# A change to a kernel

A Trainium2 kernel in raw Bass. Each change is traced through the code before it is run; then its result is given, and at the end why.

## The inputs

The reference program's inputs, by name, type and shape:

~~~text
x: float32 [6250, 256]
src: int32 [200000]
dst: int32 [200000]
edge_attr_128: float32 [200000, 128]
node_vec1: float32 [6250, 1]
node_vec1_n2: float32 [6250, 1]
L0_gnn_z_in: float32 [512, 256]
L0_gnn_z_out: float32 [512, 256]
L0_gnn_W_cent: float32 [1, 256]
L0_gnn_b_cent: float32 [256]
L0_gnn_W_vor: float32 [1, 256]
L0_gnn_b_vor: float32 [256]
L0_gnn_W_sum: float32 [128, 256]
L0_gnn_b_sum: float32 [256]
L0_mix_Wqkv: float32 [256, 768]
L0_mix_Wout: float32 [256, 256]
L0_mix_gamma: float32 [256]
L0_ffn_attention_mask: float32 [8, 1, 1, 512]
L0_ffn_wr: float32 [256, 1]
L0_ffn_br: float32 [1]
L0_ffn_w1: float32 [256, 1024]
L0_ffn_b1: float32 [1024]
L0_ffn_w2: float32 [1024, 256]
L0_ffn_b2: float32 [256]
L1_gnn_W_l: float32 [256, 256]
L1_gnn_b_l: float32 [256]
L1_gnn_W_r: float32 [256, 256]
L1_gnn_gamma: float32 [256]
L1_gnn_beta: float32 [256]
L1_mix_w_qkv: float32 [256, 768]
L1_mix_b_qkv: float32 [768]
L1_mix_kln_g: float32 [32]
L1_mix_kln_b: float32 [32]
L1_mix_vln_g: float32 [32]
L1_mix_vln_b: float32 [32]
L1_mix_w1: float32 [256, 256]
L1_mix_b1: float32 [256]
L1_mix_w2: float32 [256, 256]
L1_mix_b2: float32 [256]
L1_ffn_gamma: float32 [256]
L1_ffn_beta: float32 [256]
L1_ffn_Wr: float32 [256, 8]
L1_ffn_br: float32 [8]
L1_ffn_W1: float32 [8, 256, 512]
L1_ffn_b1: float32 [8, 512]
L1_ffn_W2: float32 [8, 512, 256]
L1_ffn_b2: float32 [8, 256]
~~~

## The kernel

This version passes the check below. Parts that the changes do not touch are left out, as marked.

~~~python
from contextlib import ExitStack
import concourse.bass as bass
from concourse import mybir
F32 = mybir.dt.float32
BF16 = mybir.dt.bfloat16
I32 = mybir.dt.int32
U32 = mybir.dt.uint32
I16 = mybir.dt.int16
U16 = mybir.dt.uint16
ALU = mybir.AluOpType
ACT = mybir.ActivationFunctionType
AX = mybir.AxisListType.X
# ... lines 13 to 15 left out
Q = 128
EF = E // Q
TAIL = E - Q * EF
EC = -(-(EF + 1) // 32) * 32
EPAD = EC - EF
TS = 256
PAD_KEY = 99999
HI, LOW, ABREAST = 42, 150, 3
# ... lines 24 to 67 left out
    def step(self, ins):
        ins.then_inc(self.sem, 1)
        self.k += 1
        if self.i is None:
            self.base += 1
            self.k = 0
            self.eng.wait_ge(self.sem, self.base)
        else:
            at(self.eng, self.sem, self.i * self.per + (self.base + self.k), self.passed)
def bcast_rows(ap, rows):
    return ap.rearrange("(a d) -> a d", a=1).to_broadcast([rows, ap.shape[0]])
def program(nc, a, out):
# ... lines 80 to 101 left out
    def load_values(eng, table, first, count, top_value, low=0):
        return nc.values_load_multi_w_load_instructions(table[0:1, bass.ds(first, count)], engines=[eng.engine],
                                                        min_val=low, max_val=top_value,
                                                        skip_runtime_bounds_check_because="the tables are clamped where they are made")[1]
    counts_d = nc.dram_tensor("degree_counts", (2, ABREAST, HI * LOW), F32, kind="Internal").ap()
# ... lines 107 to 114 left out
    XT = sbuf(top, "XT", [128, NT * TS])
# ... lines 116 to 119 left out
    iota_f = sbuf(top, "iota_f", [128, 128])
# ... lines 121 to 164 left out
    def sort_dve(dve, ch, tools, hi, width, edges, tab_b, tab_s, first2, signs, base=None):
# ... lines 166 to 168 left out
        def count_block(b, u):
            if not isinstance(b, int) or b >= 2:
                at(dve, block_counted, b - 1, passed["dve"])
            dve.tensor_scalar(mask[:, u * EC:u * EC + hi.shape[1]], hi, iota_f[:, bass.ds(b, 1)], 0.0,
                              ALU.is_equal, ALU.add, accum_out=cnt[:, bass.ds(b, 1)]).then_inc(block_counted, 1)
# ... lines 174 to 191 left out
        ch.step(dve.tensor_scalar(col[0:NT, 1:2], col[0:NT, 0:1], (width - 1) / 2, 1.0 / width, ALU.add, ALU.mult))
        ch.step(dve.tensor_scalar(col[0:NT, 1:2], col[0:NT, 1:2], MAGIC, -MAGIC, ALU.add, ALU.add))
        ch.step(dve.scalar_tensor_tensor(out=col[0:NT, 2:3], in0=col[0:NT, 1:2], scalar=-float(width),
# ... lines 195 to 206 left out
        for q, bank in ((0, 3), (1, 0)):
            ch.step(dve.scalar_tensor_tensor(out=row[0:1, q * h:(q + 1) * h], in0=win_f[0:1, q * h:(q + 1) * h],
                                             scalar=float(width), in1=ps[0:1, bank, 0:h], op0=ALU.mult, op1=ALU.add))
# ... lines 210 to 263 left out
        ch.step(dve.scalar_tensor_tensor(out=pair_code, in0=turn[0:1, :], scalar=float(OF_PLACE), in1=block[0:1, :], op0=ALU.mult, op1=ALU.add))
# ... lines 265 to 283 left out
    def rank_edges(dve, ch, hi, before, mask, rank, pos_f, pos):
        with dve.Fori(0, NT // 2) as i:
            ch.enter(i, 6)
            for u in range(2):
                b = i * 2 + u
                m = mask[:, u * EC:(u + 1) * EC]
                ch.step(dve.tensor_scalar(m, hi[:], iota_f[:, bass.ds(b, 1)], None, ALU.is_equal))
# ... lines 291 to 300 left out
    src_f, dst_f = XT[:, 0 * EC:1 * EC], XT[:, 1 * EC:2 * EC]
    win_f = XT[:, 4 * EC:4 * EC + NW2]
    pos_f = XT[:, 2 * EC:3 * EC]
    s01 = ExitStack()
    pair = sbuf(s01, "pair", [Q, EC * 2], I32)
    pos_src = sbuf(s01, "pos_src", [Q, EC], I32)
# ... lines 307 to 310 left out
    hi_src = sbuf(s01, "hi_src", [Q, EC], BF16)
    hi_dst = sbuf(s01, "hi_dst", [Q, EC], BF16)
    pad_pos = sbuf(s01, "pad_pos", [Q, EPAD])
    above = sbuf(s01, "above", [128, 64])
    with ExitStack() as ctx:
        src_i = sbuf(ctx, "src_i", [Q, EC], I32)
        dst_i = sbuf(ctx, "dst_i", [Q, EC], I32)
        rank = XT[:, 3 * EC:4 * EC]
        mask = sbuf(ctx, "mask", [Q, 2 * EC], BF16)
        signs = sbuf(ctx, "signs", [Q, 2 * EC], BF16)
# ... lines 321 to 372 left out
        def _(pool):
            pool.memset(src_i[:, EF:EC], NT * P).then_inc(pads_set, 1)
            pool.memset(dst_i[:, EF:EC], NT * P).then_inc(pads_set, 1)
# ... lines 376 to 389 left out
        def _(dve):
            ch = chain("dve", dve)
            dve.wait_ge(iotas, 6)
            ch.step(dve.tensor_copy(iota_f[:], free_i[:]))
            ch.step(dve.tensor_copy(small[:, 0:1], part_i[:]))
            ch.step(dve.tensor_scalar(ident[:], iota_f[:], small[:, 0:1], None, ALU.is_equal))
            ch.step(dve.tensor_scalar(lower[:], iota_f[:], small[:, 0:1], None, ALU.is_gt))
# ... lines 397 to 399 left out
            ch.step(dve.tensor_scalar(blockdiag[:], fblk_f[:], small[:, 1:2], None, ALU.is_equal))
            ch.step(dve.tensor_scalar(above[:], iota_f[:, 0:64], -1.0, 0.5, ALU.mult, ALU.add))
# ... lines 402 to 404 left out
            ch.step(dve.tensor_scalar(pos_f[:, EF:EC], pad_pos[:], -float(EA + EB), None, ALU.add))
# ... lines 406 to 424 left out
        def _(act):
            act.wait_ge(hi_ready, 1)
            for b in range(SIGN_FROM, NT + 1):
                if b >= SIGN_FROM + 2:
                    act.wait_ge(signs_summed, b - SIGN_FROM - 1)
                act.activation(signs[:, b % 2 * EC:b % 2 * EC + CA], hi_src[:, 0:CA], ACT.Sign, bias=above[:, b:b + 1],
# ... lines 431 to 443 left out
    def XTt(t, k):
        return XT[:, bass.ds(t * TS + k * P, P)]
    ACC = (NT + 1) * P
    acc = XT[:, 0:ACC]
    with s01, ExitStack() as ctx:
# ... lines 449 to 451 left out
        w_qkv = sbuf(ctx, "w_qkv", [128, EC])
# ... lines 453 to 460 left out
        lane_i, lane, z_base = sbuf(ctx, "lane_i", [128, 1], I32), sbuf(ctx, "lane", [128, 1]), sbuf(ctx, "z_base", [128, ZC])
        gamma = sbuf(ctx, "gamma", [P, D])
        KT_STEPS = [(t, m, min(4, NT - t)) for t in range(0, NT, 4) for m in range(2)]
        SLOTS, GROUP = 3, 4 * ABREAST
        LO, STEP = GROUP * LOW, GROUP * (LOW + HI)
        GROUPS = [(c, min(GROUP, EF + 1 - c)) for c in range(0, EF + 1, GROUP)]
        dst_digits = XT[:, 5 * EC:6 * EC].bitcast(BF16)
        digits = ((sbuf(ctx, "src_high", [Q, EC], BF16), sbuf(ctx, "src_low", [Q, EC], BF16)), (dst_digits[:, 0:EC], dst_digits[:, EC:2 * EC]))
        hots = sbuf(ctx, "hots", [Q, SLOTS * STEP], BF16)
        xn = hots[0:P, 0:4 * D].bitcast(F32)
        cv = hots[0:P, 4 * D:12 * D].bitcast(F32)
        deg_out = sbuf(ctx, "deg_out", [P, NT])
        grown, shift, norm_ready = sbuf(ctx, "a_grown", [P, NT]), sbuf(ctx, "a_shift", [P, NT]), sem("norm_ready")
        kmax_t = sbuf(ctx, "kmax_t", [128, 26])
        kmax = sbuf(ctx, "kmax", [128, 2])
        neg_kmax = sbuf(ctx, "neg_kmax", [128, D])
        LAG = 2
        PLACES = LAG + 1
        k_exp = sbuf(ctx, "k_exp", [P, PLACES * D])
        v_one = sbuf(ctx, "v_one", [P, PLACES * 2 * 129])
        q_sb = sbuf(ctx, "q_sb", [P, PLACES * D])
        q_m = sbuf(ctx, "q_m", [P, PLACES * HEADS])
        q_s = sbuf(ctx, "q_s", [P, PLACES * HEADS])
        rsum = sbuf(ctx, "rsum", [128, 2])
        ctxn = sbuf(ctx, "ctxn", [128, 2 * 128])
        ctxt = sbuf(ctx, "ctxt", [128, 2 * 128])
        pqkv = psum(ctx, "pqkv", 4)
        pq, pkv = pqkv[:, 0:2, :], pqkv[:, 2:4, :]
        dst_tools = (None, sbuf(ctx, "d_cnt", [Q, NT]), sbuf(ctx, "d_tot", [Q, NT]),
                     sbuf(ctx, "d_first", [Q, NT]), sbuf(ctx, "d_col", [64, 8]), sbuf(ctx, "d_col_i", [64, 2], I32),
                     XT[:, 0:NW2], XT[:, NW2:2 * NW2], win_f, pqkv, sem("d_counted"), sem("d_summed"))
        dst_cum_at = XT[:, 2 * NW2:3 * NW2]
        src_b_tools = dst_tools[:-2] + (sem("b_counted"), sem("b_summed"))
        src_b_sums, src_b_summed = ctxn[:, 0:64], sem("src_b_summed")
        src_c_tools = dst_tools[:-2] + (sem("c_counted"), sem("c_summed"))
        src_c_sums, src_c_summed = ctxt[:, 0:64], sem("src_c_summed")
        split = XT[:, 3 * EC:4 * EC]
        dst_signs = XT[:, 7 * EC:8 * EC].bitcast(BF16)
# ... lines 499 to 505 stand in the diff
        masks = XT[:, 6 * EC:6 * EC + 3 * 512].bitcast(BF16).rearrange("p (m c) -> p m c", m=3)
# ... lines 507 to 512 stand in the diff
        ring_out = [sem(f"ring_out{h}") for h in range(RINGS)]
        keys_put = sem("keys_put")
        pos_dst, dst_mask = w_qkv[:].bitcast(I32), XT[:, 3 * EC:4 * EC].bitcast(BF16)
        dst_rank, dst_pos_f = XT[:, 0:EC], XT[:, EC:2 * EC]
        pair_stage = sbuf(ctx, "pair_stage", [Q, 2 * 8], I32)
        pair_words = sbuf(ctx, "pair_words", [Q, 2 * 16], I32)
        pair_out = [sem("pair_out0"), sem("pair_out1")]
        pairs_out, dst_ranked, dst_rank_steps, pair_steps = (sem(s) for s in ("pairs_out", "dst_ranked", "dst_rank_steps", "pair_steps"))
        rank_step, ranked = sem("rank_step"), sem("ranked")
        onehot_ready, counted_to, counts_kept, counts_turned = (sem(s) for s in ("onehot_ready", "counted_to", "counts_kept", "counts_turned"))
        counts_out, counts_in = sem("counts_out"), sem("counts_in")
        kept, by_tile = hots[:, 0:4 * ABREAST * LOW].bitcast(F32), hots[0:NT, 4 * ABREAST * LOW:4 * ABREAST * (LOW + P)].bitcast(F32)
        xn_ready, xt_ready, xt_stored = sem("xn_ready"), sem("xt_ready"), sem("xt_stored")
        cv_ready, sg_ready = sem("cv_ready"), sem("sg_ready")
        kt_ready, kt_read, kmax_ready, kmax_row, kmax_row_in = (sem(s) for s in ("kt_ready", "kt_read", "kmax_ready", "kmax_row", "kmax_row_in"))
        qkv_ready, kv_stored, qs_ready, qexp_ready, qn_ready, qt_ready, qt_stored, ctx_done = (
            sem(s) for s in ("qkv_ready", "kv_stored", "qs_ready", "qexp_ready", "qn_ready", "qt_ready", "qt_stored", "ctx_done"))
        ctxn_ready, ctxt_ready, ctxt_in, wmix_ready, wmix_in = (sem(s) for s in ("ctxn_ready", "ctxt_ready", "ctxt_in", "wmix_ready", "wmix_in"))
        o_ready, o_read, o_normed, r_raised = (sem(s) for s in ("o_ready", "o_read", "o_normed", "r_raised"))
        RC, A_WINS, A_HOTS, A_PART, A_FROM = R1 * (ED + 1), 8, 4, 9, 106
        a_win_in = [sem(f"a_win_in{s}") for s in range(A_WINS)]
        xt_free, a_hot_ready, a_summed, a_added = (sem(s) for s in ("xt_free", "a_hot_ready", "a_summed", "a_added"))
        def a_win(g):
            o = ACC + g % A_WINS * RC
            return XT[:, o:o + RC]
        def a_hot(g):
            return hots[:].bitcast(F32)[:, g % A_HOTS * R1 * P:(g % A_HOTS + 1) * R1 * P]
        block = ctx.enter_context(nc.Block())
        attr = a["edge_attr_128"][0:Q * EF, :].rearrange("(p c) d -> p c d", c=EF)
        ring4 = ring[:].rearrange("p (h c w) -> p h c w", h=RINGS, c=HC)
        pair_w = pair[:].rearrange("p (c w) -> p c w", w=2)
        @block.sync
        def _(sp):
            def load(n):
                h, count = n % RINGS, min(HC, EF - n * HC)
                if n >= RINGS:
                    sp.wait_ge(ring_out[h], n // RINGS * 16 * HC)
                if count:
                    sp.dma_start(ring4[:, h, 0:count, 0:ED], attr[:, n * HC:n * HC + count, :]).then_inc(ring_in[h], 16)
# ... lines 552 to 574 left out
        def _(pool):
# ... lines 576 to 578 left out
            def scatter_pairs_all(pool):
# ... lines 580 to 592 left out
                with pool.Fori(1, EC // 16) as i:
                    pair_ch.base -= 2
                    pair_ch.enter(i, 2)
                    scatter_pairs(i)
                    pair_ch.base += 2
                    pair_ch.leave(EC // 16 - 1)
                for h in range(2):
                    pool.wait_ge(pair_out[h], 128 * (EC // 16))
            def put_keys(n):
                h, count = n % RINGS, min(HC, EF + 1 - n * HC)
                two_loads = n == UNITS - 1 and count > 1
                pool.wait_ge(ring_in[h], 16 * (n // RINGS + 1 + two_loads))
                pool.tensor_copy(ring4[:, h, 0:count, ED], pair_w[:, n * HC:n * HC + count, 0]).then_inc(keys_put, 1)
            pool.wait_ge(ranked, 1)
            put_keys(0)
            for n in range(UNITS):
                if n + 1 < UNITS:
                    put_keys(n + 1)
                pool.wait_ge(keys_put, n + 1)
                for c in range(n * HC, min((n + 1) * HC, EF + 1)):
                    for k in range(1, len(CHUNKS)):
                        if c == CHUNKS[k][0]:
                            pool.wait_ge(ranked, k + 1)
                    pool.indirect_dma_start(rows_a_d if c < CA else rows_b_d if c < CB else rows_c_d, bass.IndirectOffsetOnAxis(ap=pos_src[:, c:c + 1].bitcast(U32), axis=0),
                                            ring4[:, n % RINGS, c - n * HC, :], None).then_inc(ring_out[n % RINGS], 16)
            for h in range(RINGS):
                pool.wait_ge(ring_out[h], 16 * sum(min(HC, EF + 1 - n * HC) for n in range(h, UNITS, RINGS)))
            falls = pool.value_load(unsorted[0:1, 0:1], min_val=0, max_val=E)
            with pool.If(falls != 0):
                scatter_pairs_all(pool)
        @block.vector
        def _(dve):
            ch = chain("dve", dve)
            def split_digits():
                for keys, (high, low) in zip((src_f, dst_f), digits):
                    ch.step(dve.tensor_scalar(split[:], keys, -(LOW - 1) / 2, 1.0 / LOW, ALU.add, ALU.mult))
                    ch.step(dve.tensor_scalar(high[:], split[:], MAGIC, -MAGIC, ALU.add, ALU.add))
                    ch.step(dve.scalar_tensor_tensor(out=low[:], in0=high[:], scalar=-float(LOW), in1=keys, op0=ALU.mult, op1=ALU.add))
            def onehots(high, low, which):
                for t, (c, width) in enumerate(GROUPS):
                    n = t + which * len(GROUPS)
# ... lines 634 to 645 stand in the diff
                at_step = {}
                def scans(b):
                    return pqkv[:, b % 2 * 2:b % 2 * 2 + 2, :].rearrange("p b c -> p (b c)")[:, 0:n]
                def step(kind, b, ins):
                    ins.then_inc(rank_step, 1)
                    rank_steps[0] += 1
                    at_step[kind, b] = rank_steps[0]
                def after(*ops):
                    seen = [at_step[op] for op in ops if op in at_step]
                    if seen:
                        dve.wait_ge(rank_step, max(seen))
                def mask_block(b):
                    after(("place", b - 3))
                    step("mask", b, dve.tensor_scalar(masks[:, b % 3, 0:n], hi_src[:, lo:lo + n], iota_f[:, b:b + 1], None, ALU.is_equal))
                def scan_block(b):
                    after(("mask", b), ("place", b - 2))
                    step("scan", b, dve.tensor_tensor_scan(scans(b), masks[:, b % 3, 0:n], zeros[:, 0:n], first[:, b:b + 1],
                                                           ALU.add, ALU.bypass))
                def place_block(b):
                    after(("scan", b), ("place", b - 1))
                    step("place", b, dve.copy_predicated(out, masks[:, b % 3, 0:n].bitcast(U16), scans(b)))
                dve.wait_ge(rank_step, rank_steps[0])
                if 0 < k < OWN:
                    dve.wait_ge(chunk_summed[k - 1], NT + 1)
                    below = chunk_sums[k - 1]
                    step("counts", k, dve.tensor_tensor(below[:, 0:NT], below[:, 0:NT], below[:, 1:NT + 1], ALU.subtract))
                    after(("counts", k))
                    step("first", k, dve.scalar_tensor_tensor(out=first[:], in0=below[:, 0:NT], scalar=0.5, in1=first[:], op0=ALU.mult, op1=ALU.add))
                    after(("first", k))
                mask_block(0)
                mask_block(1)
                scan_block(0)
                for b in range(NT):
                    if b < NT - 2:
                        mask_block(b + 2)
                    if b < NT - 1:
                        scan_block(b + 1)
                    place_block(b)
                dve.wait_ge(rank_step, rank_steps[0])
                dve.tensor_copy(pos_src[:, lo:lo + n], out).then_inc(ranked, 1)
            rank_steps = [1]
            dve.memset(zeros, 0.0).then_inc(rank_step, 1)
            for k in range(OWN):
                rank_chunk(k, first_src)
            dve.wait_ge(ranked, OWN)
            split_digits()
            for k, tools, cols, width, edges, wins, first, sums, summed in (
                    (OWN, src_b_tools, slice(CA, CB), W1, EB, slice(NWA, NWA + NWB), first_src_b, src_b_sums, src_b_summed),
                    (OWN + 1, src_c_tools, slice(CB, EC), W3, EL, slice(NWA + NWB, NW1), first_src_c, src_c_sums, src_c_summed)):
                sort_dve(dve, ch, tools, hi_src[:, cols], width, edges, win1_b[:, wins], win1_s[:, wins], first,
                         (sums, summed, 0), win1_base[:, wins])
                rank_chunk(k, first)
# ... lines 698 to 705 stand in the diff
            for which in range(2):
                dve.tensor_copy(kept[0:ABREAST * HI, which * ABREAST * LOW:(which + 1) * ABREAST * LOW],
                                pqkv[0:ABREAST * HI, which, 0:ABREAST * LOW]).then_inc(counts_kept, 1)
            dve.wait_ge(counts_in, 32)
            dve.wait_ge(counts_turned, 1)
            for which, deg in ((0, deg_out), (1, deg_in)):
                ch.step(dve.tensor_copy(deg[:], ptr[0:P, which, 0:NT]))
            ch.step(dve.tensor_scalar(z_idx[0:P, :], deg_out[:], float(MAX_DEGREE - 1), None, ALU.min))
            by_target = by_tile[:, ABREAST * P:2 * ABREAST * P]
            ch.step(dve.tensor_tensor(deg_row[:], by_target[:, 0:P], by_target[:, P:2 * P], ALU.add))
            ch.step(dve.tensor_tensor(deg_row[:], deg_row[:], by_target[:, 2 * P:3 * P], ALU.add))
            ch.step(dve.tensor_scalar(deg_row[:], deg_row[:], float(MAX_DEGREE - 1), None, ALU.min))
            dve.wait_ge(lanes, 1)
            ch.step(dve.tensor_copy(lane[:], lane_i[:]))
            dve.tensor_scalar(z_base[:], iota_f[:, 0:ZC], 128.0, None, ALU.mult).then_inc(lanes, 1)
            layer_stats(dve, ch, Rt)
            dve.wait_ge(weights_in, 128)
            ch.step(dve.tensor_tensor(shift[:], mean[:], rstd[:], ALU.mult))
            ch.step(dve.tensor_scalar(shift[:], shift[:], -1.0, None, ALU.mult))
            dve.tensor_scalar(grown[:], rstd[:], 1.0, None, ALU.add).then_inc(norm_ready, 1)
            dve.wait_ge(norm_ready, 1)
            def add_terms(t, u):
                c = cv[:, u * 2 * D:(u + 1) * 2 * D]
                dve.wait_ge(sg_ready, t + 1)
                dve.wait_ge(xn_ready, t + 1)
                ch.step(dve.scalar_tensor_tensor(out=Rt(t), in0=Rt(t), scalar=grown[:, t:t + 1], in1=c[:, 0:D], op0=ALU.mult, op1=ALU.add))
                ch.step(dve.scalar_tensor_tensor(out=Rt(t), in0=c[:, D:2 * D], scalar=shift[:, t:t + 1], in1=Rt(t), op0=ALU.add, op1=ALU.add))
            def terms(t, u, i):
                if later(t):
                    add_terms(t - 2, u)
                for k in range(2):
                    ins = dve.scalar_tensor_tensor(out=cv[:, (2 * u + k) * D:(2 * u + k + 1) * D], in0=wcv[:, 2 * k * D:(2 * k + 1) * D],
                                                   scalar=nvec[:, bass.ds(t + k * NT, 1)], in1=wcv[:, (2 * k + 1) * D:(2 * k + 2) * D],
                                                   op0=ALU.mult, op1=ALU.add)
                ins.then_inc(cv_ready, 1)
            each_tile(terms)
            add_terms(NT - 2, 0)
            add_terms(NT - 1, 1)
            for n, (g, m, width) in enumerate(KT_STEPS):
                dve.wait_ge(kt_ready, n + 1)
                dve.tensor_reduce(kmax_t[:, n:n + 1], pqkv[:, n % 4, 0:width * P], AX.X, ALU.max).then_inc(kt_read, 1)
# ... lines 747 to 750 left out
            dve.tensor_scalar(neg_kmax[0:1, :], pctx[0:1, 0, 0:D], -1.0, None, ALU.mult).then_inc(kmax_row_in, 1)
# ... lines 752 to 755 left out
            def q_below_max(t):
# ... lines 757 to 762 left out
                dve.tensor_tensor(s3, q3, qm.unsqueeze(2).to_broadcast([P, HEADS, HD]), ALU.subtract).then_inc(qs_ready, 1)
            def q_share(t):
# ... lines 765 to 768 left out
                dve.tensor_tensor(s3, s3, qs.unsqueeze(2).to_broadcast([P, HEADS, HD]), ALU.mult).then_inc(qn_ready, 1)
# ... lines 770 to 775 left out
            for m in range(2):
                ch.step(dve.reciprocal(rsum[:, m:m + 1], pctx[:, 0, 129 * m + 128:129 * m + 129]))
                ch.step(dve.tensor_scalar(ctxn[:, m * 128:(m + 1) * 128], pctx[:, 0, 129 * m:129 * m + 128], rsum[:, m:m + 1], None, ALU.mult))
                dve.tensor_tensor(ctxn[:, m * 128:(m + 1) * 128], ctxn[:, m * 128:(m + 1) * 128], blockdiag[:], ALU.mult).then_inc(ctxn_ready, 1)
            dve.wait_ge(ctxt_ready, 2)
            for m in range(2):
                dve.tensor_copy(ctxt[:, m * 128:(m + 1) * 128], ptr[:, m, 0:128]).then_inc(ctxt_in, 1)
# ... lines 783 to 786 left out
            def out_stats(t, u, i):
                at(dve, o_read, t + 1, passed["dve"])
                dve.bn_stats(stats[:, bass.ds(t * 6, 6)], XT[0:P, bass.ds(t * TS, D)]).then_inc(stats_done, 1)
# ... lines 790 to 793 left out
            def normed(t):
                o = XT[0:P, t * TS:t * TS + D]
                dve.tensor_scalar(o, o, mean[:, t:t + 1], rstd[:, t:t + 1], ALU.subtract, ALU.mult).then_inc(o_normed, 1)
                dve.scalar_tensor_tensor(out=Rt(t), in0=b_sum[:], scalar=deg_out[:, t:t + 1], in1=Rt(t), op0=ALU.mult, op1=ALU.add).then_inc(r_raised, 1)
            def add_mix(i):
                o, r = (x[0:P, i * WIDE * TS:(i + 1) * WIDE * TS].rearrange("p (w d) -> p w d", w=WIDE) for x in (XT, R))
                dve.wait_ge(o_normed, (i + 1) * WIDE)
                ch.step(dve.tensor_tensor(o, o, gamma[:].unsqueeze(1).to_broadcast([P, WIDE, D]), ALU.mult))
# ... lines 802 to 807 left out
            def add_z(t):
                dve.wait_ge(z_ready, t + 1)
                dve.tensor_tensor(Rt(t), Rt(t), pqkv[0:P, t % 4, 0:D], ALU.add).then_inc(z_added, 1)
            dve.wait_ge(lanes, 2)
            for t in range(NT):
# ... lines 813 to 815 left out
                dve.scalar_tensor_tensor(out=z_hot(t).rearrange("p (c n) -> p c n", c=ZC), in0=ptr[:, t % 2, 0:P].unsqueeze(1).to_broadcast([128, ZC, P]),
                                         scalar=lane[:, 0:1], in1=z_base[:].unsqueeze(2).to_broadcast([128, ZC, P]),
                                         op0=ALU.subtract, op1=ALU.is_equal).then_inc(z_hot_ready, 1)
# ... lines 819 to 822 left out
            with dve.If(falls != 0):
                dst_ch = Chain(dve, dst_rank_steps, passed["dve"])
                dst_ch.step(dve.memset(dst_pos_f[:, 0:EF], 0.0))
                dst_ch.step(dve.tensor_copy(dst_pos_f[:, EF:EC], pad_pos[:]))
# ... lines 827 to 829 left out
            def add_window(g, b):
# ... lines 831 to 836 left out
                dve.tensor_tensor(tile, tile, pqkv[:, g % 4, 0:P], ALU.add).then_inc(a_added, 1)
            blocks = []
            for g in range(NWA + NWB + 2):
                if g < NWA + NWB:
                    dve.wait_ge(a_win_in[g % A_WINS], g // A_WINS * 16 + 16)
                    keys = a_win(g).rearrange("p (r c) -> p r c", r=R1)[:, :, ED]
                    dve.scalar_tensor_tensor(out=a_hot(g).rearrange("p (r n) -> p r n", r=R1),
                                             in0=keys.unsqueeze(2).to_broadcast([128, R1, P]), scalar=win1_base[:, g:g + 1],
                                             in1=iota_f[:, 0:P].unsqueeze(1).to_broadcast([128, R1, P]),
                                             op0=ALU.subtract, op1=ALU.is_equal).then_inc(a_hot_ready, 1)
# ... lines 847 to 851 left out
        def _(act):
            for (lo, end), sums, summed in zip(CHUNKS, chunk_sums, chunk_summed):
                for b in range(NT + 1):
                    if b >= 2:
                        act.wait_ge(summed, b - 1)
                    act.activation(dst_signs[:, b % 2 * EC:b % 2 * EC + end - lo], hi_src[:, lo:end], ACT.Sign, bias=above[:, b:b + 1],
                                   accum_out=sums[:, b:b + 1]).then_inc(summed, 1)
                act.wait_ge(summed, NT + 1)
            for lo, end, sums, summed in ((CA, CB, src_b_sums, src_b_summed), (CB, EC, src_c_sums, src_c_summed)):
                for b in range(NT + 1):
                    if b >= 2:
                        act.wait_ge(summed, b - 1)
                    act.activation(dst_signs[:, b % 2 * EC:b % 2 * EC + end - lo], hi_src[:, lo:end], ACT.Sign, bias=above[:, b:b + 1],
                                   accum_out=sums[:, b:b + 1]).then_inc(summed, 1)
                act.wait_ge(summed, NT + 1)
            for b in range(NT + 1):
                if b >= 2:
                    act.wait_ge(dst_summed, b - 1)
                act.activation(dst_signs[:, b % 2 * EC:(b % 2 + 1) * EC], hi_dst[:], ACT.Sign, bias=above[:, b:b + 1],
                               accum_out=dst_sums[:, b:b + 1]).then_inc(dst_summed, 1)
            act.wait_ge(counts_kept, 2)
            for which in range(2):
                for v in range(ABREAST):
                    act.dma_start(counts_d[which, v, :].rearrange("(h l) -> h l", l=LOW),
                                  kept[v * HI:(v + 1) * HI, (which * ABREAST + v) * LOW:(which * ABREAST + v + 1) * LOW]).then_inc(counts_out, 16)
            act.wait_ge(counts_out, 16 * 2 * ABREAST)
            for which in range(2):
                act.dma_start(by_tile[:, which * ABREAST * P:(which + 1) * ABREAST * P].rearrange("t (v p) -> t v p", v=ABREAST),
                              counts_d[which, :, 0:N].rearrange("v (t p) -> t v p", p=P)).then_inc(counts_in, 16)
            finish_stats_act(act)
            act.wait_ge(norm_ready, 1)
            def store_xt(t):
                act.wait_ge(xt_ready, t + 1)
                act.copy(XT[:, t * TS:t * TS + 2 * P], ptr[:, t % 2, 0:2 * P]).then_inc(xt_stored, 1)
# ... lines 886 to 896 left out
            def store_qt(t, u):
                at(act, qt_ready, t + 1, passed["act"])
                act.copy(XT[:, bass.ds(t * TS, 2 * P)], ptr[:, u, 0:2 * P]).then_inc(qt_stored, 1)
# ... lines 900 to 906 left out
                         pkv[0:P, t % 2, D:2 * D].rearrange("p (m c) -> p m c", m=2)).then_inc(kv_stored, 1)
                act.wait_ge(qs_ready, t + 1)
                act.activation(q_sb[:, w * D:(w + 1) * D], q_sb[:, w * D:(w + 1) * D], ACT.Exp).then_inc(qexp_ready, 1)
            for t in range(NT):
                exps(t)
                if t >= LAG:
                    store_qt(t - LAG, t % 2)
            for t in range(NT - LAG, NT):
                store_qt(t, t % 2)
            def store_out(t, u, i):
                act.wait_ge(o_ready, t + 1)
                act.copy(XT[0:P, t * TS:t * TS + D], pqkv[0:P, t % 4, 0:D]).then_inc(o_read, 1)
            each_tile(store_out)
            load_rows(act, z_table, a["L0_gnn_z_in"]).then_inc(z_in, 16)
            finish_stats_act(act)
            act.wait_ge(xt_free, 1)
            def scattered(part):
                part = min(part, UNITS - 1)
                act.wait_ge(ring_out[part % RINGS], 16 * sum(min(HC, EF + 1 - n * HC) for n in range(part % RINGS, part + 1, RINGS)))
            def scattered_all(cols):
                for h in range(RINGS):
                    act.wait_ge(ring_out[h], 16 * HC * len(range(h, -(-cols // HC), RINGS)))
            scattered_all(CA)
            for g in range(NWA + NWB):
                if g < NWA and g % A_PART == 0:
                    scattered(A_FROM + g // A_PART)
                if g == NWA:
                    scattered_all(CB)
                n = g if g < NWA else g - NWA
                if n % 8 == 0:
                    starts = load_values(act, win1_s, g, min(8, (NWA if g < NWA else NWA + NWB) - g), EA if g < NWA else EB)
                if g >= A_WINS:
                    act.wait_ge(a_summed, g - A_WINS + 1)
                act.dma_start(a_win(g), (rows_a_d if g < NWA else rows_b_d)[bass.ds(starts[n % 8], W1), :].rearrange("(p r) c -> p (r c)", p=128)).then_inc(a_win_in[g % A_WINS], 16)
        @block.tensor
        def _(pe):
            def count(which):
                for t, (c, width) in enumerate(GROUPS):
                    n = t + which * len(GROUPS)
# ... lines 946 to 953 stand in the diff
            pairs_pe(pe, dst_tools, dst_cum_at)
            count(0)
            count(1)
            pe.wait_ge(counts_in, 32)
            for which in range(2):
                for v in range(ABREAST):
                    mm = pe.matmul(ptr[0:P, which, 0:NT], by_tile[:, (which * ABREAST + v) * P:(which * ABREAST + v + 1) * P], ident[0:NT, 0:NT],
                                   start=(v == 0), stop=(v == ABREAST - 1))
            mm.then_inc(counts_turned, 1)
            def transpose_x(t, u, i):
                at(pe, xn_ready, t + 1, passed["pe"])
                if later(t):
                    at(pe, xt_stored, t - 1, passed["pe"])
                for k in range(2):
                    mm = pe.transpose(ptr[:, u, k * P:(k + 1) * P], xn[:, u * D + k * 128:u * D + (k + 1) * 128], ident[0:P, 0:P])
                mm.then_inc(xt_ready, 1)
            each_tile(transpose_x)
            pe.wait_ge(mix_w_in, 32)
            pe.wait_ge(xt_stored, NT)
            for n, (t, m, width) in enumerate(KT_STEPS):
                if n >= 4:
                    pe.wait_ge(kt_read, n - 3)
                for k in range(2):
                    x4 = XT[:, t * TS:(t + width) * TS].rearrange("p (w c) -> p w c", w=width)[:, :, k * P:(k + 1) * P]
                    mm = pe.matmul(pqkv[:, n % 4, 0:width * P].rearrange("p (w c) -> p w c", w=width),
                                   w_qkv[:, k * 768 + D + m * 128:k * 768 + D + (m + 1) * 128], x4, start=(k == 0), stop=(k == 1))
                mm.then_inc(kt_ready, 1)
            pe.wait_ge(kmax_ready, 1)
            for m in range(2):
                mm = pe.matmul(pctx[0:1, 0, m * 128:(m + 1) * 128], kmax[:, m:m + 1], ident[:], start=True, stop=True)
            mm.then_inc(kmax_row, 1)
            pe.wait_ge(kmax_row_in, 1)
            def context(t):
                u, w = t % 2, t % PLACES
                pe.wait_ge(kv_stored, 2 * t + 2)
                for m in range(2):
                    mm = pe.matmul(pctx[:, 0, m * 129:(m + 1) * 129], k_exp[:, w * D + m * 128:w * D + (m + 1) * 128],
                                   v_one[:, w * 258 + m * 129:w * 258 + (m + 1) * 129], start=(t == 0 and m == 0), stop=True, skip_group_check=True)
# ... lines 992 to 995 left out
                for k in range(2):
                    mm = pe.transpose(ptr[:, u, k * P:(k + 1) * P], q_sb[:, w * D + k * 128:w * D + (k + 1) * 128], ident[0:P, 0:P])
                mm.then_inc(qt_ready, 1)
            def qkv(t, u, i):
# ... lines 1000 to 1004 left out
                pe.matmul(pkv[0:P, u, 0:2 * D], XTt(t, 0), w_qkv[:, D:3 * D], start=True, stop=False, skip_group_check=True)
                pe.matmul(pkv[0:P, u, 0:D], ones[:, 0:P], neg_kmax[:], start=False, stop=False, skip_group_check=True)
                mm = pe.matmul(pkv[0:P, u, 0:2 * D], XTt(t, 1), w_qkv[:, 768 + D:768 + 3 * D], start=False, stop=True, skip_group_check=True)
# ... lines 1008 to 1015 left out
            for m in range(2):
                pe.transpose(ptr[:, m, 0:128], ctxn[:, m * 128:(m + 1) * 128], ident[:]).then_inc(ctxt_ready, 1)
# ... lines 1018 to 1021 left out
            def attend(t, u, i):
                if t >= 4:
                    pe.wait_ge(o_read, t - 3)
                for k in range(2):
                    mm = pe.matmul(pqkv[0:P, t % 4, 0:D], XTt(t, k), w_mix[:, k * D:(k + 1) * D], start=(k == 0), stop=(k == 1))
                mm.then_inc(o_ready, 1)
            each_tile(attend)
            def spread_degrees(t):
                if t >= 2:
                    pe.wait_ge(z_hot_ready, t - 1)
                pe.matmul(ptr[:, t % 2, 0:P], ident[0:NT, t:t + 1].to_broadcast([NT, 128]), deg_row[:], start=True, stop=True).then_inc(deg_spread, 1)
# ... lines 1033 to 1036 left out
            for t in range(NT):
# ... lines 1038 to 1040 left out
                for c in range(ZC):
                    mm = pe.matmul(pqkv[0:P, t % 4, 0:D], z_hot(t)[:, c * P:(c + 1) * P], z_table[:, c * D:(c + 1) * D], start=(c == 0), stop=(c == ZC - 1))
# ... lines 1043 to 1046 left out
            for g in range(NWA + NWB):
# ... lines 1048 to 1050 left out
                for r in range(R1):
                    mm = pe.matmul(pqkv[:, g % 4, 0:P], a_win(g)[:, r * (ED + 1):r * (ED + 1) + ED], a_hot(g)[:, r * P:(r + 1) * P],
# ... lines 1053 to 1055 left out
    with s12, ExitStack() as ctx:
# ... lines 1057 to 1064 left out
        py = psum(ctx, "py", 2)
# ... lines 1066 to 1095 left out
        def _(dve):
# ... lines 1097 to 1108 left out
            for g in range(NWC + 2):
                if g < NWC:
# ... lines 1111 to 1113 left out
                    dve.scalar_tensor_tensor(out=hot[:, g % 4 * R3 * P:(g % 4 + 1) * R3 * P].rearrange("p (r n) -> p r n", r=R3),
                                             in0=keys.unsqueeze(2).to_broadcast([128, R3, P]), scalar=win1_base[:, NWA + NWB + g:NWA + NWB + g + 1],
                                             in1=iota_f[:, 0:P].unsqueeze(1).to_broadcast([128, R3, P]),
                                             op0=ALU.subtract, op1=ALU.is_equal).then_inc(hot_ready, 1)
# ... lines 1118 to 1163 left out
    def XTg(g, k):
        return XT[:, bass.ds(g * 2 * TS, 2 * TS)].rearrange("p (t c) -> p t c", t=2)[:, :, k * P:(k + 1) * P]
# ... lines 1166 to 1184 left out
    with ExitStack() as ctx:
# ... lines 1186 to 1207 left out
        ptr = psum(ctx, "f_ptr", 2)
        ph = psum(ctx, "f_ph", 4)
        py = psum(ctx, "f_py", 2)
        total = ptr[0:P, 0, 511:512]
# ... lines 1212 to 1225 left out
        def y_of(t):
            return XT[0:P, t * TS:t * TS + D]
# ... lines 1228 to 1262 left out
        def _(dve):
# ... lines 1264 to 1267 left out
            def norm(g):
# ... lines 1269 to 1279 left out
                dve.tensor_tensor(p2, x2.rearrange("p (v d) -> p v d", v=2), wr[:].unsqueeze(1).to_broadcast([P, 2, D]), ALU.mult).then_inc(prod_ready, 1)
# ... lines 1281 to 1286 left out
            need, low, cand, part, gain = (cur[:, j:j + 1] for j in range(5))
# ... lines 1288 to 1290 left out
            def ask(j):
                k, v, bit = level_of(j)
                if j == FIRST[k]:
# ... lines 1294 to 1297 left out
                    ch.step(dve.memset(low, 0.0))
                if bit < 16:
                    ch.step(dve.tensor_tensor(cand, low, pow2[:, bit:bit + 1], ALU.add))
                ch.step(dve.tensor_scalar(hit[:, 0:NT], v, cand if bit < 16 else low, 0.0, ALU.is_ge if bit < 16 else ALU.is_gt,
                                          ALU.add, accum_out=part))
                dve.sem_inc(sum_asked)
            def take(j):
                k, v, bit = level_of(j)
                dve.wait_ge(sum_given, j + 1)
                if bit < 16:
                    ch.step(dve.tensor_scalar(gain, total, need, pow2[:, bit:bit + 1], ALU.is_ge, ALU.mult))
                    ch.step(dve.tensor_tensor(low, low, gain, ALU.add))
                else:
                    ch.step(dve.tensor_copy(gain, total))
                    ch.step(dve.tensor_tensor(need, need, gain, ALU.subtract))
                    ch.step(dve.tensor_scalar(hit[:, (k + 1) * NT:(k + 2) * NT], v, low, None, ALU.is_gt))
                    ch.step(dve.tensor_scalar(sel[:], v, low, None, ALU.is_equal))
                if j + 1 < PARTS:
                    ask(j + 1)
            def choose():
                ch.step(dve.tensor_scalar(sel[:], key[:, 2 * NT:3 * NT], low, None, ALU.is_ge))
# ... lines 1319 to 1383 left out
        def _(act):
            finish_stats_act(act)
            def store_xt(t):
                act.wait_ge(xt_ready, t + 1)
                act.copy(XT[:, t * TS:t * TS + 2 * P], ptr[:, t % 2, 0:2 * P]).then_inc(xt_stored, 1)
# ... lines 1389 to 1408 left out
            for t in range(NT):
                act.wait_ge(rows_t, t + 1)
                act.copy(XT[:, t * TS:t * TS + 2 * P], ptr[:, t % 2, 0:2 * P]).then_inc(rows_stored, 1)
# ... lines 1412 to 1415 left out
        def _(pe):
            def transposes(t, ready, stored, out):
# ... lines 1418 to 1420 left out
                for k in range(2):
                    mm = pe.transpose(ptr[:, t % 2, k * P:(k + 1) * P], xn_of(t)[:, k * 128:(k + 1) * 128], ident[0:P, 0:P])
# ... lines 1423 to 1469 left out
            def project(t):
# ... lines 1471 to 1473 left out
                for k in range(2):
                    mm = pe.matmul(py[0:P, t % 2, 0:D], XT[:, t * TS + k * P:t * TS + (k + 1) * P], w_near[:, k * D:(k + 1) * D], start=(k == 0), stop=(k == 1))
# ... lines 1476 to 1482 left out
    with ExitStack() as ctx:
# ... lines 1484 to 1519 left out
        numbers = psum(ctx, "g_numbers", 1)[:, 0, 0:P]
# ... lines 1521 to 1568 left out
        def _(dve):
# ... lines 1570 to 1578 left out
            def norm_kv(t, s):
# ... lines 1580 to 1586 left out
                if s == 4:
                    if not first(t):
                        at(dve, ctx_done, t, passed["dve"])
                    dve.tensor_tensor(by_group, by_group, hm[:].unsqueeze(2).to_broadcast([P, 16, HD]), ALU.subtract).then_inc(kv_c, 1)
# ... lines 1591 to 1594 left out
                if s == 6:
                    at(dve, sd_r, t + 1, passed["dve"])
                    ch.step(dve.reciprocal(hv[:], hv[:]))
                    ch.step(dve.tensor_tensor(by_group, by_group, hv[:].unsqueeze(2).to_broadcast([P, 16, HD]), ALU.mult))
                if s == 7:
                    ch.step(dve.tensor_tensor(by_head(kv), by_head(kv), lng[:].unsqueeze(1).to_broadcast([P, HEADS, 2 * HD]), ALU.mult))
                    for j in range(2):
                        dve.tensor_tensor(by_head(kn[:, j * D:(j + 1) * D]), by_head(kv)[:, :, j * HD:(j + 1) * HD],
                                          lnb[:, j * HD:(j + 1) * HD].unsqueeze(1).to_broadcast([P, HEADS, HD]), ALU.add).then_inc(kn_ready, 1)
# ... lines 1604 to 1632 left out
            def windows(i, part=None):
                for s in range(U):
# ... lines 1635 to 1638 left out
                    dve.scalar_tensor_tensor(out=hot[:, (s % 4) * 2 * P:(s % 4 + 1) * 2 * P].rearrange("p (r n) -> p r n", r=2),
                                             in0=keys.unsqueeze(2).to_broadcast([128, 2, P]), scalar=block_first[:, bass.ds(block_of(codes[g]), 1)],
                                             in1=numbers.unsqueeze(1).to_broadcast([128, 2, P]),
                                             op0=ALU.subtract, op1=ALU.is_equal).then_inc(hot_ready, 1)
# ... lines 1643 to 1658 left out
            ch.step(dve.tensor_scalar(block_first[:], iota_f[:, 0:NT + 1], float(P), None, ALU.mult))
            ch.step(dve.tensor_copy(numbers, iota_f[:, 0:P]))
# ... lines 1661 to 1706 left out
        def _(pe):
# ... lines 1708 to 1721 left out
            def context(t):
                at(pe, kn_ready, 2 * t + 2, passed["pe"])
                for m in range(2):
                    mm = pe.matmul(pc[:, 0, m * 128:(m + 1) * 128], kn[:, m * 128:(m + 1) * 128],
                                   kn[:, D + m * 128:D + (m + 1) * 128], start=first(t) and m == 0, stop=True, skip_group_check=True)
# ... lines 1727 to 1808 left out
    with s56, ExitStack() as ctx:
# ... lines 1810 to 1844 left out
        def turned(j):
            return XT[:, j % TURNED * 512:j % TURNED * 512 + 4 * P]
# ... lines 1847 to 1855 left out
        def _(dve):
# ... lines 1857 to 1892 left out
            every_tile = lambda x: x[:].unsqueeze(1).to_broadcast([P, WIDE, D])
# ... lines 1894 to 1901 left out
            of_tile = lambda x: x[:].unsqueeze(2).to_broadcast([P, NT, KE])
            of_expert = lambda x: x.unsqueeze(1).to_broadcast([P, NT, KE])
# ... lines 1904 to 1934 left out
        def _(pe):
# ... lines 1936 to 1941 left out
            for t in range(NT):
                pe.wait_ge(sq_ready, t + 1)
                pe.matmul(s_var[0:P, 0, 0:D], ones[0:P, 0:P], sq_of(t), start=(t == 0), stop=(t == NT - 1), skip_group_check=True).then_inc(sq_used, 1)
# ... lines 1945 to 1977 left out
    with ExitStack() as ctx:
# ... lines 1979 to 1992 left out
        with ExitStack() as c1:
# ... lines 1994 to 2021 left out
            def kept(t):
                return XT[0:P, t * TS:t * TS + D]
            def lo_hot(j):
                o = j // BATCH % PLACES * ONE + j % BATCH * 128
                return XT[0:P, o:o + 128]
            def hi_hots(n):
                o = n % PLACES * ONE + BATCH * 128
                return XT[0:P, o:o + BATCH * NHI]
# ... lines 2030 to 2048 left out
            def _(dve):
# ... lines 2050 to 2056 left out
                for f in range(KE):
                    for first, last, op in ((0, f, ALU.is_gt), (f + 1, KE, ALU.is_ge)):
                        if last > first:
                            got3 = prod[:].rearrange("p (t e) -> p t e", e=KE)[:, :, first:last]
                            ch.step(dve.tensor_tensor(got3, l3[:, :, f:f + 1].to_broadcast([P, NT, last - first]), l3[:, :, first:last], op))
# ... lines 2062 to 2069 left out
                ch.step(dve.tensor_tensor(l3, l3, best[:].unsqueeze(2).to_broadcast([P, NT, KE]), ALU.subtract))
# ... lines 2071 to 2082 left out
                def pick(k, values, out):
                    ch.step(dve.tensor_scalar(prod[:], rank[:], float(k), None, ALU.is_equal))
# ... lines 2085 to 2091 left out
                whole, low = pos_i[:, 0:NT * 2], pos_i[:, NT * 2:2 * NT * 2]
                ch.step(dve.tensor_copy(whole, pos[:]))
                ch.step(dve.tensor_scalar(low, whole, 127, None, ALU.bitwise_and))
                ch.step(dve.tensor_scalar(whole, whole, 7, None, ALU.arith_shift_right))
                ch.step(dve.tensor_copy(lo[:], low))
                ch.step(dve.tensor_copy(hi[:], whole))
                for n in range(NT * 2 // BATCH):
# ... lines 2099 to 2102 left out
                    dve.tensor_tensor(hi_hots(n).rearrange("p (j h) -> p j h", h=NHI), iota_f[0:P, 0:NHI].unsqueeze(1).to_broadcast([P, BATCH, NHI]),
                                      hi[:, n * BATCH:(n + 1) * BATCH].unsqueeze(2).to_broadcast([P, BATCH, NHI]), ALU.is_equal).then_inc(hots_ready, 1)
                    for j in range(n * BATCH, (n + 1) * BATCH):
                        dve.tensor_scalar(lo_hot(j), iota_f[0:P, :], lo[:, j:j + 1], entry[:, j:j + 1], ALU.is_equal, ALU.mult).then_inc(hots_ready, 1)
                c3 = cmp[:].rearrange("p (w e) -> p w e", e=KE)
                ch.step(dve.tensor_tensor(c3, iota_f[0:P, 0:NWM].unsqueeze(2).to_broadcast([P, NWM, KE]),
                                          ends.unsqueeze(1).to_broadcast([P, NWM, KE]), ALU.is_ge))
# ... lines 2110 to 2112 left out
                ch.step(dve.tensor_scalar(free[:], pinv[:, 0, 0:NHI], 0.0, None, ALU.is_equal))
# ... lines 2114 to 2119 left out
                ch.step(dve.tensor_tensor(l3, l3, tot[:].unsqueeze(2).to_broadcast([P, NT, KE]), ALU.mult))
# ... lines 2121 to 2129 left out
            def _(pe):
# ... lines 2131 to 2133 left out
                for n in range(NT * 2 // BATCH):
                    for j in range(n * BATCH, (n + 1) * BATCH):
                        pe.wait_ge(hots_ready, n + 1 + j + 1)
                        mm = pe.matmul(pinv[:, 0, 0:NHI], lo_hot(j), hi_hots(n)[:, j % BATCH * NHI:(j % BATCH + 1) * NHI],
                                       start=(j == 0), stop=(j == NT * 2 - 1), skip_group_check=True)
# ... lines 2139 to 2141 left out
        with ExitStack() as c2:
            XW, LOADED = 4, 8
            sizes = (XW * V * D, 2 * 2 * MW, 2 * 2 * EXP_H, 2 * NH * MW, 2 * V * D)
            xw, xT, w1s, hT, yw = (XT[:, sum(sizes[:j]):sum(sizes[:j + 1])] for j in range(5))
# ... lines 2146 to 2264 left out
        with ExitStack() as c3:
            LOADS, WIDE = 16, 2
            by_token = moe_y_d[0:2 * N, :].rearrange("(t p k) d -> p t (k d)", p=P, k=2)
            yg = XT[0:P, 0:LOADS * 2 * D]
# ... lines 2269 to 2315 left out
~~~

## The check

Each version is built for the chip and then run in the instruction-level simulator with its race detector on. The run must end, and the outputs must be finite and agree with the reference within bounds. A version can fail by a data race, a semaphore race, a deadlock, NaN or inf, wrong values, a read of memory that it has not written, or a refusal by the build. The simulator fills memory that was never written with NaN and refuses most reads of bytes that still belong to an earlier tile.

## Change 1, to the kernel above

~~~diff
--- before.py
+++ after.py
@@ -499,7 +499,7 @@
         dst_sums, dst_summed = ctxn[:, 64:128], sem("dst_summed")
         ptr = psum(ctx, "ptr", 2)
         pctx = psum(ctx, "pctx", 1)
-        numbers = pctx[:, 0, 0:LOW]
+        numbers = ptr[:].rearrange("p b c -> p (b c)").bitcast(BF16)[:, 0:LO].rearrange("p (n c) -> p n c", c=GROUP)
         zeros = ptr[:].rearrange("p b c -> p (b c)")
         CHUNKS = ((0, 64), (64, 256), (256, CA), (CA, CB), (CB, EC))
         OWN = 3
@@ -507,6 +507,10 @@
         chunk_sums, chunk_summed = (ctxn[:, 128:192], ctxn[:, 192:256]), (sem("chunk_summed0"), sem("chunk_summed1"))
         weights_in, mix_w_in, v_ones = sem("weights_in"), sem("mix_w_in"), sem("v_ones")
         lanes, z_in, deg_spread, z_hot_ready, z_ready, z_added = (sem(s) for s in ("lanes", "z_in", "deg_spread", "z_hot_ready", "z_ready", "z_in_added"))
+        def low_hots(o):
+            return hots[:, o:o + LO].rearrange("p (n c) -> p n c", c=GROUP)
+        def high_hots(o):
+            return hots[:, o + LO:o + STEP].rearrange("p (n c) -> p n c", c=GROUP)
         def z_hot(t):
             return hots[:].bitcast(F32)[:, t % 2 * ZC * P:(t % 2 + 1) * ZC * P]
         ring_in = [sem(f"ring_in{h}") for h in range(RINGS)]
@@ -634,12 +638,10 @@
                     o = n % SLOTS * STEP
                     if n >= SLOTS:
                         dve.wait_ge(counted_to, n - SLOTS + 1)
-                    dve.tensor_tensor(hots[:, o:o + width * LOW].rearrange("p (c n) -> p c n", c=width),
-                                      numbers[:, 0:LOW].unsqueeze(1).to_broadcast([Q, width, LOW]),
-                                      low[:, c:c + width].unsqueeze(2).to_broadcast([Q, width, LOW]), ALU.is_equal)
-                    dve.tensor_tensor(hots[:, o + LO:o + LO + width * HI].rearrange("p (c n) -> p c n", c=width),
-                                      numbers[:, 0:HI].unsqueeze(1).to_broadcast([Q, width, HI]),
-                                      high[:, c:c + width].unsqueeze(2).to_broadcast([Q, width, HI]), ALU.is_equal).then_inc(onehot_ready, 1)
+                    dve.tensor_tensor(low_hots(o)[:, :, 0:width], numbers[:, 0:LOW, 0:width],
+                                      low[:, c:c + width].unsqueeze(1).to_broadcast([Q, LOW, width]), ALU.is_equal)
+                    dve.tensor_tensor(high_hots(o)[:, :, 0:width], numbers[:, 0:HI, 0:width],
+                                      high[:, c:c + width].unsqueeze(1).to_broadcast([Q, HI, width]), ALU.is_equal).then_inc(onehot_ready, 1)
             def rank_chunk(k, first):
                 lo, n = CHUNKS[k][0], CHUNKS[k][1] - CHUNKS[k][0]
                 out = pos_f[:, lo:lo + n]
@@ -698,8 +700,8 @@
                 dve.wait_ge(ranked, k + 1)
             dve.wait_ge(ranked, len(CHUNKS))
             pairs_dve(dve, ch, dst_tools, dst_cum_at, first_dst, (dst_sums, dst_summed))
-            ch.step(dve.tensor_copy(numbers[:, 0:128], iota_f[:]))
-            ch.step(dve.tensor_scalar(numbers[:, 128:LOW], iota_f[:, 0:LOW - 128], 128.0, None, ALU.add))
+            ch.step(dve.tensor_copy(numbers[:, 0:128, :], iota_f[:].unsqueeze(2).to_broadcast([Q, 128, GROUP])))
+            ch.step(dve.tensor_scalar(numbers[:, 128:LOW, :], iota_f[:, 0:LOW - 128].unsqueeze(2).to_broadcast([Q, LOW - 128, GROUP]), 128.0, None, ALU.add))
             for which, (high, low) in enumerate(digits):
                 onehots(high, low, which)
             dve.wait_ge(counted_to, 2 * len(GROUPS))
@@ -946,8 +948,10 @@
                     o = n % SLOTS * STEP
                     pe.wait_ge(onehot_ready, n + 1)
                     for j in range(0, width, ABREAST):
-                        mm = pe.matmul(pqkv[0:ABREAST * HI, which, 0:ABREAST * LOW], hots[:, o + LO + j * HI:o + LO + (j + ABREAST) * HI],
-                                       hots[:, o + j * LOW:o + (j + ABREAST) * LOW], start=(c + j == 0), stop=True, skip_group_check=True)
+                        mm = pe.matmul(pqkv[0:ABREAST * HI, which, 0:ABREAST * LOW].rearrange("p (c n) -> p c n", c=ABREAST),
+                                       high_hots(o)[:, :, j:j + ABREAST].rearrange("p n c -> p c n"),
+                                       low_hots(o)[:, :, j:j + ABREAST].rearrange("p n c -> p c n"),
+                                       start=(c + j == 0), stop=True, skip_group_check=True)
                     mm.then_inc(counted_to, 1)
             sort_pe(pe, src_b_tools, NWB)
             sort_pe(pe, src_c_tools, NWC)
~~~

### Trace

1. The diff, hunk by hunk.
   - Hunk 1 moves `numbers` from `pctx[:, 0, 0:LOW]` to a BF16 view of `ptr`, shaped [128, 150, 12].
   - Hunk 2 adds `low_hots(o)` and `high_hots(o)`, views of a `hots` slot as [128, 150, 12] and [128, 42, 12].
   - Hunk 3 rewrites the two one-hot compares in `onehots` for that digit-major layout. The `counted_to` wait and the `onehot_ready` increment stay.
   - Hunk 4 fills the new `numbers` with two VectorE instructions under `ch.step`.
   - Hunk 5 gives the matmuls in `count` 3-D operands with a step of 12 elements. The `onehot_ready` wait and `counted_to` increment stay.

2. Does the new view fit? The line `ABREAST = 3` sets GROUP = 4 * 3 = 12, LO = 12 * 150 = 1800 and STEP = 12 * 192 = 2304. `ptr = psum(ctx, "ptr", 2)` has 2 banks, 1024 fp32 or 2048 BF16 elements per partition. The slice `[:, 0:LO]` takes 1800 of them, 3600 of 4096 bytes. It crosses the bank line at element 1024, which is n = 85, c = 4. The view is in bounds, and no new space is allocated.

3. Do `low_hots` and `high_hots` stay within a slot? Slot 0 has low digits at 0..1799 and high digits at 1800..2303. Slot 1 starts at 2304, slot 2 at 4608 and ends at 6911. `hots` holds SLOTS * STEP = 6912. `high_hots` has 504 elements = 42 * 12, so its rearrange is exact. The slots do not overlap.

4. The compare operands, first full trip with c = 0 and width = 12. The output is [128, 150, 12]. `numbers[:, 0:LOW, 0:width]` is [128, 150, 12], and `low[:, 0:12].unsqueeze(1).to_broadcast([Q, LOW, width])` is the same. The high compare is [128, 42, 12] throughout. Only `numbers` is in PSUM, while `low` and `high` are SBUF tensors or views of `XT`. The limit of one PSUM tensor input on VectorE holds. A BF16 PSUM read at an element-aligned address is allowed.

5. Is a slot rewritten while PE still reads it? For n = 0, 1, 2 there is no wait. For n = 3, o = 0 and `dve.wait_ge(counted_to, n - SLOTS + 1)` waits for 1, raised by the last matmul of group 0. For n = 4 the wait is for 2, on slot 1. A middle trip, n = 30, reuses slot 0 and waits for 28, the completion of group 27. The last n is 2 * len(GROUPS) - 1 and waits for group n - 3. TensorE matmuls complete in program order, so the last matmul's increment covers its group. The reuse is ordered.

6. Does the new layout leave unwritten columns in a partial group? The compares fill `0:width` in each digit row. PE steps j by 3 and reads j..j+2. If width were 10, j = 9 would read columns 10 and 11. The definition of E is in lines left out. The old code read `(j + ABREAST) * LOW` elements under the same j loop while writing only `width * LOW`. A ragged width would have counted stale one-hots there too and spoiled the degrees that this check compares. Thus EF + 1 must be a multiple of 3, and the last width a multiple of 3. The new compares fill every column read, including at the final j = width - 3.

7. Are the matmul operands still the same mathematically? The stationary operand becomes [128, 3, 42] after the rearrange, 126 columns in the order c, n. The moving operand is [128, 3, 150], 450 columns in that order. The output is `pqkv[0:126, which, 0:450]` viewed as [126, 3, 150]. The row is c * 42 + high and the column c * 150 + low, as `kept` and the `counts_d` DMAs expect. 450 fp32 take 1800 bytes, within one bank. The partition step of each operand stays dim 0, and no later dim moves between partitions. For c + j = 0 `start` is true and later matmuls accumulate. For `which` = 1 the bank is another one. The values are unchanged.

8. Does `numbers` overwrite live `zeros` or get overwritten by PE? `zeros` is the same two banks. Its readers are `scan_block` instructions inside `rank_chunk`. Each chunk has `dve.wait_ge(rank_step, rank_steps[0])` before its final copy, and `dve.wait_ge(ranked, len(CHUNKS))` stands before `pairs_dve`. The fill therefore follows every scan. On PE, `sort_pe` and `pairs_pe` are given `dst_tools` or copies, whose PSUM entry is `pqkv`; their bodies are left out. The next printed PE write to `ptr` is the `counts_turned` group. It stands after `pe.wait_ge(counts_in, 32)`, which follows `counts_out`, `counts_kept`, and `dve.wait_ge(counted_to, 2 * len(GROUPS))`. All reads of `numbers` have ended by then.

9. Bank conflicts during counting: VectorE reads the `ptr` banks while PE writes `pqkv[.., which, ..]`. These are separate `psum` allocations in other banks. The printed ACT instructions of that period have SBUF operands only, the signs and sums. Nothing collides.

10. Same-engine ordering of the fill: `ch.step` waits after each instruction on its own increment, so both fills are complete before the first compare. The low compare has no increment, and the following high compare carries `onehot_ready`. VectorE is a strict FIFO, and this pair has the order it had before. PE still receives n + 1 after group n.

11. Is the fill itself legal? The printed lines are `dve.tensor_copy(numbers[:, 0:128, :], iota_f[:].unsqueeze(2)...)` and `dve.tensor_scalar(numbers[:, 128:LOW, :], ...)`. The destination is `ptr[...].bitcast(BF16)`, so VectorE writes 2-byte elements into PSUM. Previously the destination was fp32 in `pctx`. The page "PSUM — Partial Sum Buffer" in the Trainium skill states that a write starting in PSUM must have a 4-byte dtype, by the ISA assert and by the back end's verifier, and that this is enforced at a static address. Both destinations have static addresses: byte 0, and element 128 * 12 = 1536, byte 3072. The 4-byte alignment of the start does not help, since the rule concerns the dtype.

12. Could the pairwise exception save it? That page describes register-held offsets that escape the check, where 2-byte pairs fill whole words in the 2x_1p mode. That mode needs 2-byte elements adjacent in the input too. Here the input is fp32 `iota_f` with a step of 0 along the 12 copies. Each element would then replace its aligned word on the chip and lose its neighbour. Even a build that let the instruction through would stand on wrong silicon behaviour. A simulator that stores 2-byte elements plainly would still see exact integers 0..149, since BF16 holds integers to 256.

13. Weighing: the layout, slot reuse, PE order, banks and aliasing with `zeros` all close. The remaining fault is the BF16 VectorE write into PSUM at a static address, met when the kernel is built and independent of schedule. Wrong values from lost half-words would only come after a build that accepted it. The forecast is that the build refuses the first `tensor_copy` into `numbers`. The doubt is whether the check's build applies that verifier rule.

Verdict before the run: the build refuses it (chance of passing: 30 in 100).

### Result

The version was refused by the build.

~~~text
AssertionError: matmul: the stationary operand (lhsT) lowers to [[6912, 128], [1, 3], [12, 42]], which must be a [K, M] pattern with exactly one free dimension (got 3 dims including the partition dim); slice or rearrange lhsT so its free dims merge (the compiler back end: "RHS AP can only have one free dimension")
  line 2317, in kernel: program(nc, args, out)
  line 943, in program: @block.tensor
  line 959, in _: count(0)
  line 951, in count: mm = pe.matmul(pqkv[0:ABREAST * HI, which, 0:ABREAST * LOW].rearrange("p (c n) -> p c n", c=ABREAST),
~~~

## Trying a fix

The message names the stationary operand of `count(0)`: row step 6912 over 128 partitions, then free dims [1, 3] and [12, 42]. `high_hots` puts a digit's 12 columns side by side, so three columns of 42 digits have steps 1 and 12. Merging them would need the outer step to be 12 * 42 or, in the other order, 3. Step 7 checked the values, not the one-free-dim limit. The same matmul stands for both `which`; its moving operand and output may keep two free dims, like `x4`. The high slot must therefore lie column by column, 42 digits each, with a transposed view for the compare. That keeps the low layout and `numbers`. The BF16 PSUM fill of steps 11 and 12 is also mended: the pattern is staged in slot 0 of `hots` and copied as 900 F32 words.

~~~diff
--- before.py
+++ after.py
@@ -511,5 +511,5 @@
             return hots[:, o:o + LO].rearrange("p (n c) -> p n c", c=GROUP)
         def high_hots(o):
-            return hots[:, o + LO:o + STEP].rearrange("p (n c) -> p n c", c=GROUP)
+            return hots[:, o + LO:o + STEP].rearrange("p (c n) -> p n c", c=GROUP)
         def z_hot(t):
             return hots[:].bitcast(F32)[:, t % 2 * ZC * P:(t % 2 + 1) * ZC * P]
@@ -701,6 +701,7 @@
             dve.wait_ge(ranked, len(CHUNKS))
             pairs_dve(dve, ch, dst_tools, dst_cum_at, first_dst, (dst_sums, dst_summed))
-            ch.step(dve.tensor_copy(numbers[:, 0:128, :], iota_f[:].unsqueeze(2).to_broadcast([Q, 128, GROUP])))
-            ch.step(dve.tensor_scalar(numbers[:, 128:LOW, :], iota_f[:, 0:LOW - 128].unsqueeze(2).to_broadcast([Q, LOW - 128, GROUP]), 128.0, None, ALU.add))
+            ch.step(dve.tensor_copy(low_hots(0)[:, 0:128, :], iota_f[:].unsqueeze(2).to_broadcast([Q, 128, GROUP])))
+            ch.step(dve.tensor_scalar(low_hots(0)[:, 128:LOW, :], iota_f[:, 0:LOW - 128].unsqueeze(2).to_broadcast([Q, LOW - 128, GROUP]), 128.0, None, ALU.add))
+            ch.step(dve.tensor_copy(zeros[:, 0:LO // 2], hots[:, 0:LO].bitcast(F32)))
             for which, (high, low) in enumerate(digits):
                 onehots(high, low, which)
@@ -950,5 +951,5 @@
                     for j in range(0, width, ABREAST):
                         mm = pe.matmul(pqkv[0:ABREAST * HI, which, 0:ABREAST * LOW].rearrange("p (c n) -> p c n", c=ABREAST),
-                                       high_hots(o)[:, :, j:j + ABREAST].rearrange("p n c -> p c n"),
+                                       hots[:, o + LO + j * HI:o + LO + (j + ABREAST) * HI],
                                        low_hots(o)[:, :, j:j + ABREAST].rearrange("p n c -> p c n"),
                                        start=(c + j == 0), stop=True, skip_group_check=True)
~~~

The stationary slice is now 126 adjacent elements, one free dim, in the order c, n that the output expects. The compare still has shape [128, 42, width], with output steps 1 and 42. The staging ends under `ch.step` before the one-hots reuse slot 0, and each F32 word carries two equal BF16 numbers unchanged. The remaining risks are the 3-D moving operand with step 12, a left-out early use of `hots`, and the copy across two PSUM banks. None looks likely. Chance of passing: 80 in 100.

The patched version passed the check.

The run confirms that one run of 126 elements is accepted as lhsT, and the moving operand's strided form with it. The patched version was not run on a chip. The patch cures the fault for the check, gives up the digit-major layout of the high half, and adds a copy with its wait. That copy was not tested alone. "must therefore lie column by column" is too strong: blocks of three columns, digit outside, merge too, with output rows reordered. That `hots` is free for staging rests partly on left-out lines.

## Why change 1 failed

The deciding rule comes from the message: lhsT must be a [K, M] pattern with exactly one free dimension. Two free dims like these, [1, 3] and [12, 42], merge only if the outer step equals the inner step times its count. Before the change, `hots[:, o + LO + j * HI:o + LO + (j + ABREAST) * HI]` kept the rule, because each column's 42 digits followed the previous column's without a gap.

On a chip. The build refuses this version, so no program exists and nothing reaches a chip.

The trace in hindsight. The forecast of a refusal was right, but by a wrong cause. Step 13 named "the first `tensor_copy` into `numbers`", while the message names the matmul's lhsT. Step 13 also says that "the layout" is among what closes; it is what failed. Step 7 found the stationary shape [128, 3, 42] but tested only partition steps, order and values, never whether the two free dims merge.

The BF16 write of step 11 is not what the message reports, and no run settles it. The patched version lacks it: it writes the pattern to `hots` and moves it into PSUM as F32 words. Step 6 rests on left-out E and on the old code passing; step 8 on left-out bodies of `sort_pe` and `pairs_pe`.

To carry over. When a change of layout puts a strided, permuted view into a matmul, write out the step and count of each free dim of lhsT and check that they merge into one. The moving operand passing with two free dims shows nothing about lhsT.
